# A change to a kernel

A Trainium2 kernel in raw Bass. Each change is traced through the code before it is run; then its result is given, and at the end why.

## The inputs

From the reference program:

~~~python
kernel_name = 'mk_hybrid_d2_jaxref_r8_6a40ac'
~~~

The reference program's inputs, by name, type and shape:

~~~text
L0_attn_a_x: float32 [1, 2048, 128]
L0_attn_a_W_r: float32 [128, 128]
L0_attn_a_W_k: float32 [128, 128]
L0_attn_a_W_v: float32 [128, 128]
L0_attn_a_W_w: float32 [128, 128]
L0_attn_a_W_o: float32 [128, 128]
L0_attn_a_u: float32 [16, 8]
L0_attn_a_tm_r: float32 [128]
L0_attn_a_tm_k: float32 [128]
L0_attn_a_tm_v: float32 [128]
L0_attn_a_tm_w: float32 [128]
L0_attn_a_ln_w: float32 [8]
L0_attn_a_ln_b: float32 [8]
L0_attn_b_W_qkv: float32 [384, 128]
L0_attn_b_W_out: float32 [128, 128]
L0_ffn_Wg: float32 [128, 8]
L0_ffn_bg: float32 [8]
L0_ffn_W1: float32 [8, 128, 256]
L0_ffn_b1: float32 [8, 256]
L0_ffn_W2: float32 [8, 256, 128]
L0_ffn_b2: float32 [8, 128]
L1_attn_a_W_q: float32 [128, 128]
L1_attn_a_W_k: float32 [128, 128]
L1_attn_a_W_v: float32 [128, 128]
L1_attn_a_b_q: float32 [128]
L1_attn_a_b_k: float32 [128]
L1_attn_a_b_v: float32 [128]
L1_attn_b_wq: float32 [128, 1024]
L1_attn_b_wk_down: float32 [128, 64]
L1_attn_b_wv_down: float32 [128, 64]
L1_attn_b_wk_up: float32 [32, 128]
L1_attn_b_wv_up: float32 [32, 128]
L1_attn_b_wo: float32 [1024, 128]
L1_ffn_W1: float32 [128, 512]
L1_ffn_b1: float32 [512]
L1_ffn_W2: float32 [512, 128]
L1_ffn_b2: float32 [128]
L1_ffn_ln_gamma: float32 [128]
L1_ffn_ln_beta: float32 [128]
L1_ffn_Wr: float32 [128, 8]
L1_ffn_br: float32 [8]
~~~

## The kernel

This version passes the check below. Parts that the changes do not touch are left out, as marked.

~~~python
from contextlib import ExitStack
import numpy as np
import concourse.bass as bass
from concourse import mybir
F32 = mybir.dt.float32
BF16 = mybir.dt.bfloat16
I32 = mybir.dt.int32
ALU = mybir.AluOpType
ACT = mybir.ActivationFunctionType
AX = mybir.AxisListType
RADD = bass.bass_isa.ReduceOp.add
P = 128
T = 2048
NT = T // P
CH = 512
NC = T // CH
TPC = CH // P
MASKED = -1.0e30
LOWEST = -3.0e38
# ... lines 20 to 45 left out
class Kernel:
# ... lines 47 to 49 left out
        sb = self.sb
        self.X = sb("X", [P, NT, P])
# ... lines 52 to 60 left out
        self.den_rope = self.cst[:, 3 * P:4 * P]
        self.den_latent = self.cst[:, 4 * P:5 * P]
        self.mask_qk = sb("mask_qk", [P, P], BF16)
        self.mask_kq = sb("mask_kq", [P, P], BF16)
        self.identb = sb("identb", [P, P], BF16)
        self.onesb = sb("onesb", [P, P], BF16)
        self.eps = sb("eps", [P, 1])
        self.PS = ctx.enter_context(nc.psum_tensor("PS", [P, 8, CH], F32))
    def sb(self, name, shape, dt=F32, ctx=None):
        return (ctx or self.ctx).enter_context(self.nc.sbuf_tensor("sb_" + name, shape, dt))
# ... lines 71 to 73 left out
    def bank(self, b, cols=CH):
        return self.PS[:, b, 0:cols]
N_CST = 5 + 8 + 2
class NormMemory:
    def __init__(self, k):
# ... lines 79 to 82 left out
        self.uses = 0
# ... lines 84 to 88 left out
        self.steps = k.sem("ln_steps")
# ... lines 90 to 97 left out
class RouterMemory:
    def __init__(self, k):
# ... lines 100 to 102 left out
        self.exps = k.sem("router_exps")
        self.steps = k.sem("router_steps")
        self.uses = self.step_count = 0
# ... lines 106 to 109 left out
class LayerNorm(Stage):
    def __init__(self, k, src, dst, dst_t, src_ready, gamma=None, beta=None, banks=(0, 1, 2, 3)):
        self.k, self.src, self.dst, self.dst_t = k, src, dst, dst_t
        self.src_ready, self.gamma, self.beta, self.banks = src_ready, gamma, beta, banks
        self.mem = k.ln_mem
        self.use = self.mem.uses
# ... lines 116 to 122 left out
    def vector(self, v):
        m, first = self.mem, self.use * (NT + 1)
        for c in range(NC):
            for sem, val in self.src_ready(c):
                v.wait_ge(sem, val)
            for n in range(c * TPC, (c + 1) * TPC):
                v.bn_stats(m.stats[:, n, :], self.src[:, n, :]).then_inc(m.steps, 1)
        for n in range(NT):
            v.wait_ge(m.steps, first + n + 1)
# ... lines 132 to 134 left out
        v.reciprocal(m.rstd[:, :], m.sd[:, :]).then_inc(m.steps, 1)
        v.wait_ge(m.steps, first + NT + 1)
# ... lines 137 to 148 left out
    def scalar(self, s):
# ... lines 150 to 152 left out
        for c in range(NC):
            s.wait_ge(m.turned, self.chunk_ready(c))
            out = self.dst_t[:, 1 + c * CH:1 + (c + 1) * CH]
            if self.gamma is None:
                s.activation(out, self.k.bank(self.banks[c]), ACT.Copy).then_inc(m.ready, 1)
# ... lines 158 to 160 left out
class Setup:
    def __init__(self, k):
        self.k = k
        sb = k.sb
# ... lines 165 to 169 left out
        self.steps = k.sem("setup_steps")
# ... lines 171 to 188 left out
        k.wqkvT = sb("wqkvT", [P, 5, P])
        k.woutT = sb("woutT", [P, 4, P])
# ... lines 191 to 197 left out
        sb = lambda n, sh, dt=F32: self.k.sb(n, sh, dt, ctx)
        self.k.wT = sb("wT", [P, 5, P])
        self.k.wvrep = sb("wvrep", [P, 8, P])
        self.rows = sb("rows", [32, P])
# ... lines 202 to 254 left out
    def sync(self, sp):
        sp.dma_start(self.k.X[:, :, :], self.k.d["L0_attn_a_x"][0].rearrange("(n p) d -> p n d", p=P)) \
            .then_inc(self.loaded_x, 16)
        for dst, src in self.loads():
            sp.dma_start(dst, src).then_inc(self.loaded, 16)
# ... lines 260 to 273 left out
    def tensor(self, pe):
        k = self.k
        pe.wait_ge(self.loaded, self.n_loaded)
        pe.wait_ge(self.steps, 1)
        n = 0
        for ins_, _ in self.groups():
# ... lines 280 to 287 left out
        ins = pe.transpose(k.PS[:, n % 2, 64:96], self.rows[:, :], k.cst[0:32, 0:32])
# ... lines 289 to 304 left out
        k, ch = self.k, Chain(v, self.steps)
# ... lines 306 to 312 left out
        for _, out in self.groups():
# ... lines 314 to 346 left out
def split_rows(ch, v, full, rest, part, out, k):
    for r in range(3):
        src = full if r == 0 else rest
# ... lines 350 to 356 left out
class Perturb:
    def __init__(self, k):
        self.k = k
        sb = k.sb
        self.steps = k.sem("perturb_steps")
# ... lines 362 to 380 left out
    def gpsimd(self, g):
        k = self.k
        ch = Chain(g, self.steps)
# ... lines 384 to 391 left out
        for out, src in ((self.a[:, 0, :], k.w1[:, 0, :]), (self.a[:, 1, :], w2), (self.ab[:, :], k.b1[:, 0, :]),
                         (self.ac[:, :], k.b1col[:, 0:1])):
# ... lines 394 to 397 left out
        g.sem_clear(self.steps)
        with g.Fori(0, 31):
# ... lines 400 to 422 left out
            g.sem_clear(self.steps)
        ch = Chain(g, self.steps)
        th = self.found[:, :].bitcast(F32)
        for i, (a, src, out) in enumerate(((self.a[:, 0, :], k.w1[:, 0, :], k.w1[:, 1, :]),
                                           (self.a[:, 1, :], w2, k.w1b[:, 1, :, :].rearrange("p m d -> p (m d)")),
                                           (self.ab[:, :], k.b1[:, 0, :], k.b1[:, 1, :]),
                                           (self.ac[:, :], k.b1col[:, 0:1], k.b1col[:, 1:2]))):
# ... lines 430 to 447 left out
        ch = Chain(v, self.rows_split)
# ... lines 449 to 455 left out
class Rwkv(Stage):
# ... lines 457 to 480 left out
        self.steps = s("steps")
        self.zeroed = s("zeroed")
    def alloc(self, ctx):
        sb = lambda n, sh: self.k.sb("rw_" + n, sh, ctx=ctx)
# ... lines 485 to 497 left out
    def vector(self, v):
# ... lines 499 to 502 left out
        def turn(c):
# ... lines 504 to 508 left out
            before = self.ht[:, bass.ds(c * CH, CH)]
# ... lines 510 to 527 left out
            v.tensor_tensor(self.o[:, :], self.o[:, :], k.bank(6), ALU.add).then_inc(self.o_sb, 1)
            v.wait_ge(self.mean, c + 1)
            v.tensor_tensor(self.oc[:, :], self.o[:, :], k.bank(1), ALU.subtract).then_inc(self.centred, 1)
# ... lines 531 to 541 left out
    def scalar(self, s):
        k = self.k
        s.wait_ge(k.setup.ready, 1)
        def turn(c):
            s.wait_ge(self.gated, c)
            for i, (out, f, kw) in enumerate(((self.r, ACT.Sigmoid, {}), (self.kk, ACT.Copy, {}),
                                              (self.v, ACT.Copy, {}), (self.w, ACT.Sigmoid, {}))):
                s.wait_ge(self.projected, c * 4 + i + 1)
                s.activation(out[:, :], k.bank(i), f, **kw).then_inc(self.taken, 1)
            s.activation(self.ek[:, :], k.bank(1), ACT.Exp, bias=k.vec[:, 4:5]).then_inc(self.taken, 1)
            for j in range(8):
# ... lines 553 to 555 left out
                s.activation(self.vj[:, b, :], k.bank(4 + b), ACT.Copy).then_inc(self.vrep_used[b], 1)
# ... lines 557 to 559 left out
            s.activation(self.sd[:, :], k.bank(2), ACT.Sqrt, bias=k.eps[:, :]).then_inc(self.dev, 1)
        each(s, NC, turn)
    def gpsimd(self, g):
        def turn(c):
            for j in range(8):
# ... lines 565 to 567 left out
                g.wait_ge(self.steps, c * self.STEPS + (3 + j - 1 if j >= 2 else 0))
                g.tensor_tensor(self.kvj[:, b, :], self.kk[:, :], self.vj[:, b, :], ALU.mult).then_inc(self.kv[b], 1)
        each(g, NC, turn)
    def tensor(self, pe):
        k = self.k
        pe.wait_ge(self.ln.ready, self.ln.all_ready)
        def turn(c):
# ... lines 575 to 579 left out
            def values(j):
# ... lines 581 to 588 left out
            pe.matmul(k.bank(0), k.group_sum, self.rk[:, :], start=True, stop=True).then_inc(self.bonus, 1)
# ... lines 590 to 597 left out
            pe.matmul(k.bank(1), k.group_mean, self.o[:, :], start=True, stop=True).then_inc(self.mean, 1)
            pe.wait_ge(self.squared, c + 1)
            pe.matmul(k.bank(2), k.group_mean, self.sq[:, :], start=True, stop=True).then_inc(self.var, 1)
# ... lines 601 to 606 left out
class Experts(Stage):
# ... lines 608 to 620 left out
    def tensor(self, pe):
        k, E, M = self.k, self.E, self.M
        uses = E * M // 4
        for sem, val in [*self.router.banks_free(), *self.needs]:
            pe.wait_ge(sem, val)
        def turn(c):
            x = self.ht[:, bass.ds(1 + c * CH, CH)]
            def hidden(e):
                for m in range(M):
                    b, n = (e * M + m) % 4, (e * M + m) // 4
                    pe.wait_ge(self.hid_used[b], self.hid0 + c * uses + n)
                    pe.matmul(k.bank(b), self.w1(e, m), x, start=True, stop=True).then_inc(self.hid[b], 1)
            def output(e):
# ... lines 634 to 638 left out
                for m in range(M):
                    q, n = (e * M + m) % 4, (e * M + m) // 4
                    pe.wait_ge(self.hid_used[q], self.hid0 + c * uses + n + 1)
# ... lines 642 to 652 left out
    def scalar(self, s):
        k, E, M = self.k, self.E, self.M
        uses = E * M // 4
        for sem, val in self.needs:
            s.wait_ge(sem, val)
        def turn(c):
            for e in range(E):
                s.wait_ge(self.out[e % 2], self.out0 + c * (E // 2) + e // 2)
                for m in range(M):
                    b, n = (e * M + m) % 4, (e * M + m) // 4
                    s.wait_ge(self.hid[b], self.hid0 + c * uses + n + 1)
                    s.activation(self.g[:, e % 2, m, :], k.bank(b), self.func, bias=self.b1(e, m)) \
                        .then_inc(self.hid_used[b], 1)
        each(s, NC, turn)
    def vector(self, v):
        k, E = self.k, self.E
        def turn(c):
            for e in range(E):
# ... lines 671 to 674 left out
                for i in range(TPC):
                    xi = k.X[:, bass.ds(c * TPC + i, 1), :]
# ... lines 677 to 682 left out
        each(v, NC, turn)
    def x_ready(self, c):
        return [(self.ready, self.ready0 + c + 1)]
class Router(Stage):
    def __init__(self, k, name, ht, ln, w, bias, top2):
        self.k, self.ht, self.ln, self.w, self.bias, self.top2 = k, ht, ln, w, bias, top2
        m = k.router_mem
        self.logits, self.shifted, self.exps, self.steps, self.read = m.logits, m.shifted, m.exps, m.steps, m.read
        self.nth, self.step0 = m.uses + 1, m.step_count
        m.uses += 1
# ... lines 693 to 700 left out
    def scalar(self, s):
        m = self.k.router_mem
        s.wait_ge(self.shifted, self.nth)
        s.activation(m.p[:, :, :], m.p[:, :, :], ACT.Exp, scale=0.2 if self.top2 else 1.0).then_inc(self.exps, 1)
    def banks_free(self):
        return [(self.read, self.nth)]
    def vector(self, v):
        k, m, ch = self.k, self.k.router_mem, Chain(v, self.steps, self.step0)
# ... lines 709 to 715 left out
        ch(v.tensor_reduce(m.a[:, :, :], m.p[:, :, :], AX.X, ALU.max))
        v.tensor_tensor(m.p[:, :, :], m.p[:, :, :], col(m.a[:, :, :]), ALU.subtract).then_inc(self.shifted, 1)
        v.wait_ge(self.exps, self.nth)
        ch(v.tensor_reduce(m.a[:, :, :], m.p[:, :, :], AX.X, ALU.add))
        ch(v.reciprocal(m.a[:, :, :], m.a[:, :, :]))
        ch(v.tensor_tensor(m.p[:, :, :], m.p[:, :, :], col(m.a[:, :, :]), ALU.mult))
        if not self.top2:
            ch(v.tensor_copy(k.gates[:, :, 0:1], m.p[:, :, 0:1]))
            ch(v.tensor_reduce(k.gates[:, :, 1:2], m.p[:, :, 1:8], AX.X, ALU.add))
# ... lines 725 to 728 left out
        for r in range(2):
            sel = m.sel[:, r, :, :]
            ch(v.tensor_reduce(m.a[:, :, :], m.left[:, :, :], AX.X, ALU.max))
            ch(v.tensor_tensor(sel, m.left[:, :, :], col(m.a[:, :, :]), ALU.is_equal))
            ch(v.tensor_tensor(sel, sel, order, ALU.mult))
            ch(v.tensor_reduce(m.a[:, :, :], sel, AX.X, ALU.max))
            ch(v.tensor_tensor(sel, sel, col(m.a[:, :, :]), ALU.is_equal))
            if r == 0:
                ch(v.scalar_tensor_tensor(m.left[:, :, :], sel, -2.0, m.left[:, :, :], ALU.mult, ALU.add))
        ch(v.tensor_tensor(m.sel[:, 0, :, :], m.sel[:, 0, :, :], m.sel[:, 1, :, :], ALU.add))
        ch(v.tensor_tensor(m.p[:, :, :], m.p[:, :, :], m.sel[:, 0, :, :], ALU.mult))
        ch(v.tensor_reduce(m.a[:, :, :], m.p[:, :, :], AX.X, ALU.add))
        ch(v.tensor_scalar(m.a[:, :, :], m.a[:, :, :], 1e-9, None, ALU.add))
        ch(v.reciprocal(m.a[:, :, :], m.a[:, :, :]))
# ... lines 743 to 749 stand in the diff
        self.sources, self.blocks, self.rows, self.kheads = sources, blocks, rows, kheads
        self.value_w, self.vheads, self.vdim, self.scale = value_w, vheads, vdim, scale
        self.den, self.wout, self.nb, self.scratch, self.rotate = den, wout, blocks_out, scratch, rotate
        self.NP = 1 + max(b[0] for b in blocks[0])
        s = lambda n: k.sem(name + "_" + n)
        self.filled = s("filled")
        self.table = s("table")
        self.projected = s("projected")
        self.split = s("split")
        self.stored = [s(f"stored{i}") for i in range(len(sources))]
        self.steps = s("steps")
# ... lines 761 to 768 stand in the diff
        self.exps = [s(f"exps{p}") for p in range(2)]
        self.weighted = s("weighted")
        self.moved = s("moved")
        self.normed = s("normed")
        self.ready = s("ready")
        self.units = [(c, kj) for c in range(NC) for kj in range((c + 1) * TPC)]
        self.plan = self.make_plan()
    def alloc(self, ctx):
        sb = lambda n, sh, dt=F32: self.k.sb(self.name + "_" + n, sh, dt, ctx)
# ... lines 778 to 787 stand in the diff
        with ExitStack() as c:
            self.PT = self.k.sb(self.name + "_PT", [P, 2, 4, CH], F32, c)
        with ExitStack() as c:
            self.parts = self.k.sb(self.name + "_parts", [P, 2, 3, CH], BF16, c)
# ... lines 792 to 823 stand in the diff
        q0 = max(0, kj - c * TPC) * P
        return g, c, kj, q0
    def chunk(self, g, c):
        return g * NC + c
    def tensor(self, pe):
        k, ns = self.k, len(self.sources)
        pe.wait_ge(self.ln.ready, self.ln.all_ready)
        def turn(c):
            for i, (w, partner, m) in enumerate(self.sources):
# ... lines 833 to 839 left out
                if partner is not None:
                    ins = pe.matmul(k.PS[0:m, b + 1, :], partner, h, start=True, stop=True)
                ins.then_inc(self.projected, 1)
        each(pe, NC, turn)
        pe.wait_ge(self.filled, 1)
        for c in range(NC):
            pe.wait_ge(self.values, max(0, c - 1))
            for i in range(TPC):
                n = c * TPC + i
                ins = pe.matmul(k.PS[:, 4 + c % 2, i * P:i * P + self.value_w.shape[-1]],
# ... lines 850 to 886 stand in the diff
            pe.wait_ge(self.moved, n + 1)
            return pe.matmul(k.bank(bank), self.den, self.O[:, n % 2, blk, :], start=True, stop=True)
        _, g, c = item
        n = self.chunk(g, c)
        pe.wait_ge(self.normed, self.nb * (n + 1))
        for i in range(TPC):
            for blk in range(self.nb):
# ... lines 894 to 921 stand in the diff
        g, c, kj, q0 = self.unit(u)
# ... lines 923 to 931 stand in the diff
            pe.wait_ge(self.exps[p], u + 1)
        for j in range(4):
            b, p0 = self.o_bank(n, j)
            v = self.V[:, kj, (4 * g + j) if self.vheads > 4 else g, :]
            ins = pe.matmul(k.PS[p0:p0 + self.vdim + 1, b, q0:CH], v, self.PT[:, u % 2, j, q0:CH],
                            start=(kj == 0), stop=(kj == last))
        ins.then_inc(self.weighted, 1)
    def scalar(self, s):
        k, v = self.k, self.vdim
        s.wait_ge(self.filled, 1)
        for c in range(NC):
            s.wait_ge(self.vproj, c + 1)
            s.activation(self.V[:, c * TPC:(c + 1) * TPC, :, 0:v],
                         k.PS[:, 4 + c % 2, :].rearrange("p (n d) -> p n d", n=TPC)[:, :, 0:self.vheads * v]
                         .rearrange("p n (h d) -> p n h d", h=self.vheads), ACT.Copy).then_inc(self.values, 1)
        total = self.NQ * len(self.units)
        for sem in self.stored:
            s.wait_ge(sem, 16 * NC)
        for u in range(total + 1):
            if u < total:
                _, _, _, q0 = self.unit(u)
                if u >= 2:
                    s.wait_ge(self.weighted, u - 1)
                for p in range(2):
                    s.wait_ge(self.scores[p], u + 1)
                    s.activation(self.PT[:, u % 2, 2 * p:2 * p + 2, q0:CH], k.PS[:, 2 * p:2 * p + 2, q0:CH],
                                 ACT.Exp, scale=self.scale).then_inc(self.exps[p], 1)
            if u:
                g, c, kj, _ = self.unit(u - 1)
                if kj == (c + 1) * TPC - 1:
                    n = self.chunk(g, c)
# ... lines 963 to 976 stand in the diff
            ch = Chain(v, self.steps, 3 + c * per)
            if self.rotate:
                v.wait_ge(self.table, 16 * c + 16)
            for i, (w, partner, m) in enumerate(self.sources):
                b = 2 * (i % 2)
                x, y, part = self.x[0:m, :], self.y[0:m, :], self.parts[0:m, i % 2, :, :]
                v.wait_ge(self.projected, c * ns + i + 1)
                if partner is not None:
# ... lines 985 to 993 left out
                ch(v.tensor_copy(part[:, 0, :], x))
                ch(v.tensor_tensor(x, x, part[:, 0, :], ALU.subtract))
                ch(v.tensor_copy(part[:, 1, :], x))
                v.tensor_tensor(part[:, 2, :], x, part[:, 1, :], ALU.subtract).then_inc(self.split, 1)
                v.wait_ge(self.split, c * ns + i + 1)
            assert ch.n == per, ch.n
        each(v, NC, turn)
        ch = Chain(v, self.steps, 3 + NC * per)
        ring = 0
# ... lines 1003 to 1046 stand in the diff
            _, g, c = item
# ... lines 1048 to 1054 stand in the diff
    def stacks(self, g):
        out = []
        qb, kb = self.blocks
        for j in range(4):
            for pas, row, parts, rep, rows in qb:
                out.append(self.stack(self.Q[:, g % 2, j, pas, :], row, parts, rep, rows, *self.q_source(g, j)))
        for j in range(self.kheads):
            for pas, row, parts, rep, rows in kb:
                out.append(self.stack(self.K[:, g % 2, j, pas, :], row, parts, rep, rows, *self.k_source(g, j)))
        return out
    def stack(self, dst, row, parts, rep, rows, src, r0):
        if rep == 1 and len(parts) == 1:
            return dst[row:row + rows, :], self.scratch[src, parts[0], r0:r0 + rows, :]
        if rep > 1:
            return (dst[row:row + rep * rows, :],
                    self.scratch[src, parts[0]:parts[0] + 1, r0:r0 + rows, :].broadcast_to([rep, rows, T]))
        n = len(parts)
        return dst[row:row + n * rows, :], self.scratch[src, 0:n, r0:r0 + rows, :]
# ... lines 1073 to 1077 left out
    def stack_dmas(self):
        return 4 * len(self.blocks[0]) + self.kheads * len(self.blocks[1])
    def sync(self, sp):
        ns = len(self.sources)
        if self.rotate:
            sp.wait_ge(self.ln.ready, self.ln.all_ready)
        for c in range(NC):
            if self.rotate:
                sp.wait_ge(self.split, c * ns)
                sp.dma_start(self.tab[:, :, :], self.k.d["rotation"][:, :, c * CH:(c + 1) * CH]).then_inc(self.table, 16)
            for i, (w, partner, m) in enumerate(self.sources):
                sp.wait_ge(self.split, c * ns + i + 1)
                sp.dma_start(self.scratch[i, :, 0:m, c * CH:(c + 1) * CH].rearrange("a p t -> p a t"),
# ... lines 1091 to 1107 stand in the diff
        s = lambda n: k.sem(name + "_" + n)
        self.projected = s("projected")
        self.q_ready = s("q_ready")
        self.k_ready = s("k_ready")
        self.vproj = s("vproj")
        self.values = s("values")
        self.tile = s("tile")
        self.scores = s("scores")
        self.maxima = s("maxima")
        self.exps = s("exps")
        self.turned = s("turned")
        self.moved = s("moved")
        self.weighted = s("weighted")
        self.added = s("added")
        self.steps = s("steps")
        self.scale = float(P ** -0.5)
    def alloc(self, ctx):
        sb = lambda n, sh, dt=F32: self.k.sb(self.name + "_" + n, sh, dt, ctx)
# ... lines 1126 to 1131 left out
        self.neg = sb("neg", [P, 2])
        self.sum = sb("sum", [P, 2])
        self.rec = sb("rec", [P, 2])
    def tensor(self, pe):
        k = self.k
        pe.wait_ge(self.ln.ready, self.ln.all_ready)
        def turn(c):
            pe.wait_ge(self.q_ready, c)
            pe.wait_ge(self.k_ready, c)
            for i in range(2):
                ins = pe.matmul(k.bank(i), k.w3[:, i, :], k.HT[:, bass.ds(1 + c * CH, CH)], start=True, stop=True)
            ins.then_inc(self.projected, 1)
        each(pe, NC, turn)
        for c in range(NC):
            if c >= 2:
                pe.wait_ge(self.values, c - 1)
# ... lines 1148 to 1154 left out
        pe.wait_ge(self.values, NC)
        def scores(i, b):
            pe.wait_ge(self.tile, i + 1)
            pe.wait_ge(self.exps, i)
            for c in range(NC):
                ins = pe.matmul(k.bank(c), self.qi[:, b, :], self.kT[:, c * CH:(c + 1) * CH], start=True, stop=True)
            ins.then_inc(self.scores, 1)
        def weigh(i, b):
            pe.wait_ge(self.exps, i + 1)
            for q in range(NC):
                if q < 2:
                    pe.wait_ge(self.moved, i * NC)
                else:
                    pe.wait_ge(self.moved, i * NC + q - 1)
# ... lines 1169 to 1173 left out
            for n in range(NT):
                if n % TPC == 0:
                    pe.wait_ge(self.moved, i * NC + n // TPC + 1)
                ins = pe.matmul(k.PS[:, 6 + b, 0:P], self.pT[:, n, :], self.v[:, n, :],
                                start=(n == 0), stop=(n == NT - 1))
            ins.then_inc(self.weighted, 1)
        scores(0, 0)
        def turn(t):
            scores(2 * t + 1, 1)
            weigh(2 * t, 0)
            scores(2 * t + 2, 0)
            weigh(2 * t + 1, 1)
        each(pe, NT // 2 - 1, turn)
# ... lines 1187 to 1189 left out
    def scalar(self, s):
        k = self.k
        def turn(c):
# ... lines 1193 to 1197 left out
        def tile(i, b):
            s.activation(self.qi[:, b, :], self.qT[:, bass.ds(i * P, P)], ACT.Copy).then_inc(self.tile, 1)
        def exps(i, b):
            s.wait_ge(self.maxima, i + 1)
            s.activation(self.pr[:, b, :], k.PS[:, 0:NC, :].rearrange("p c n -> p (c n)"), ACT.Exp,
                         bias=self.neg[:, b:b + 1], scale=self.scale, accum_out=self.sum[:, b:b + 1]) \
                .then_inc(self.exps, 1)
        def move(i, b):
            for q in range(NC):
                s.wait_ge(self.turned, i * NC + q + 1)
                if q == 0:
                    s.wait_ge(self.weighted, i)
                s.activation(self.pT[:, q * TPC:(q + 1) * TPC, :],
                             k.bank(4 + q % 2).rearrange("p (n d) -> p n d", n=TPC), ACT.Copy) \
                    .then_inc(self.moved, 1)
# ... lines 1213 to 1215 left out
        def turn(t):
# ... lines 1217 to 1226 left out
    def vector(self, v):
        k = self.k
        def turn(c):
# ... lines 1230 to 1233 left out
        for c in range(NC):
            v.wait_ge(self.vproj, c + 1)
            v.tensor_tensor(self.v[:, c * TPC:(c + 1) * TPC, :],
                            k.bank(4 + c % 2).rearrange("p (n d) -> p n d", n=TPC),
                            k.bv[:, :].rearrange("p (a d) -> p a d", a=1).broadcast_to([P, TPC, P]), ALU.add) \
                .then_inc(self.values, 1)
        def maxima(i, b, first=0):
            v.wait_ge(self.scores, i + 1)
            v.tensor_reduce(self.neg[:, b:b + 1], k.PS[:, 0:NC, :].rearrange("p c n -> p (c n)"), AX.X, ALU.max,
                            negate=True).then_inc(self.steps, 1)
            v.wait_ge(self.steps, first + 2 * i)
            v.tensor_scalar(self.neg[:, b:b + 1], self.neg[:, b:b + 1], self.scale, None, ALU.mult) \
                .then_inc(self.maxima, 1)
        def add(i, b):
            v.wait_ge(self.weighted, i + 1)
            v.reciprocal(self.rec[:, b:b + 1], self.sum[:, b:b + 1]).then_inc(self.steps, 1)
            v.wait_ge(self.steps, 2 * i + 3)
            xi = k.X[:, bass.ds(i, 1), :].rearrange("p a d -> p (a d)")
            v.scalar_tensor_tensor(xi, k.PS[:, 6 + b, 0:P], self.rec[:, b:b + 1], xi, ALU.mult, ALU.add) \
                .then_inc(self.added, 1)
        maxima(0, 0, first=1)
        def turn(t):
            maxima(2 * t + 1, 1)
            add(2 * t, 0)
            maxima(2 * t + 2, 0)
            add(2 * t + 1, 1)
        each(v, NT // 2 - 1, turn)
        maxima(NT - 1, 1)
        add(NT - 2, 0)
        i = NT - 1
        v.wait_ge(self.weighted, i + 1)
        v.reciprocal(self.rec[:, 1:2], self.sum[:, 1:2]).then_inc(self.steps, 1)
        v.wait_ge(self.steps, 2 * NT)
        v.scalar_tensor_tensor(k.X[:, i, :], k.PS[:, 7, 0:P], self.rec[:, 1:2], k.X[:, i, :], ALU.mult, ALU.add) \
# ... lines 1268 to 1272 left out
def constants():
    c = np.zeros((P, CST_COLS), np.float32)
    r = np.arange(P)
    c[:, 0:P] = np.eye(P)
    same = (r[:, None] // 8 == r[None, :] // 8).astype(np.float32)
# ... lines 1278 to 1283 left out
    c[:, 13 * P:14 * P] = np.where(r[None, :] > r[:, None], MASKED, 0.0)
    c[:, 14 * P:15 * P] = np.where(r[:, None] > r[None, :], MASKED, 0.0)
    c[:, CST_ORDER:] = 8 - np.arange(8)
    return c
def rotation():
    freqs = (np.float32(1.0) / np.float32(10000.0) ** (np.arange(0, 8, 2, dtype=np.float32) / np.float32(8))) \
        .astype(np.float32)
    ang = np.outer(freqs, np.arange(T, dtype=np.float32)).astype(np.float32)
    p = np.arange(P)
    a = ang[(p % 8) // 2]
    sign = np.where(p % 2 == 0, -1.0, 1.0).astype(np.float32)[:, None]
    return np.ascontiguousarray(np.stack([np.cos(a), sign * np.sin(a)], axis=1).astype(np.float32))
# ... lines 1296 to 1302 left out
def build(nc, d, upto=8, start=0):
    with ExitStack() as ctx:
# ... lines 1305 to 1309 left out
        def norm():
            ln = LayerNorm(k, k.X, k.H, k.HT, x_ready)
            stages.append(ln)
# ... lines 1313 to 1316 left out
            e = Experts(k, name, ln.dst_t, ln, r, lambda e, m: k.w0[:, e, m * P:(m + 1) * P],
                        lambda e, m: k.w0b[:, e, m, :], lambda e, m: k.b0[:, e, m:m + 1], k.seed0, ACT.Gelu, 8, 2)
            with ExitStack() as arena:
                e.alloc(arena)
            stages.extend([r, e])
            return e.x_ready
        def rope_attention():
# ... lines 1324 to 1330 stand in the diff
            stages.append(a)
            return a.x_ready
        def rwkv():
            ln = norm()
            rw = Rwkv(k, ln.dst_t, ln)
            with ExitStack() as arena:
                k.setup.alloc(arena)
                rw.alloc(arena)
            stages.append(rw)
# ... lines 1340 to 1343 left out
        def full_attention():
# ... lines 1345 to 1348 left out
            stages.append(a)
            return a.x_ready
        def experts1(name, first):
            with ExitStack() as arena:
# ... lines 1353 to 1355 left out
                if first:
                    stages.append(PerturbedRows(perturb))
# ... lines 1358 to 1366 left out
        def latent_attention():
# ... lines 1368 to 1372 left out
            a = CausalHeads(k, "latent", ln, 2, sources + [(k.wkv[:, :, :].rearrange("p a l -> p (a l)"), None, P)], (qb, kb), 96, 1,
                            k.wkv[:, 1, :], 2, 32, float(P ** -0.5), k.den_latent, k.wy, 2, d["latent_parts"], False)
            with ExitStack() as arena:
                a.alloc(arena)
            stages.append(a)
# ... lines 1378 to 1386 left out
        def _(sp):
            k.setup.sync(sp)
            for s in stages:
                s.sync(sp)
            for c in range(NC):
                for sem, val in x_ready(c):
                    sp.wait_ge(sem, val)
                sp.dma_start(out[:, c * TPC:(c + 1) * TPC, :], k.X[:, c * TPC:(c + 1) * TPC, :]) \
                    .then_inc(stored, 16)
            sp.wait_ge(stored, 16 * NC)
        @block.gpsimd
        def _(g):
# ... lines 1399 to 1404 left out
        def _(pe):
# ... lines 1406 to 1409 left out
        def _(act):
# ... lines 1411 to 1413 left out
        def _(v):
# ... lines 1415 to 1434 left out
~~~

## The check

Each version is built for the chip and then run in the instruction-level simulator with its race detector on. The run must end, and the outputs must be finite and agree with the reference within bounds. A version can fail by a data race, a semaphore race, a deadlock, NaN or inf, wrong values, a read of memory that it has not written, or a refusal by the build. The simulator fills memory that was never written with NaN and refuses most reads of bytes that still belong to an earlier tile.

## Change 1, to the kernel above

~~~diff
--- before.py
+++ after.py
@@ -743,7 +743,7 @@
         ch(v.tensor_tensor(k.gates[:, :, :], m.p[:, :, :], col(m.a[:, :, :]), ALU.mult))
         assert ch.n == 22, ch.n
 class CausalHeads(Stage):
-    LAG = 5
+    AHEAD = 3
     def __init__(self, k, name, ln, quads, sources, blocks, rows, kheads, value_w, vheads, vdim, scale, den, wout,
                  blocks_out, scratch, rotate):
         self.k, self.name, self.ln, self.NQ = k, name, ln, quads
@@ -761,8 +761,9 @@
         self.vproj = s("vproj")
         self.values = s("values")
         self.stacked = [s(f"stacked{b}") for b in range(2)]
-        self.ring_full = [s(f"ring_full{b}") for b in range(2)]
-        self.ring_free = [s(f"ring_free{b}") for b in range(2)]
+        self.R = 4 - blocks_out
+        self.ring_full = [s(f"ring_full{b}") for b in range(self.R)]
+        self.ring_free = [s(f"ring_free{b}") for b in range(self.R)]
         self.maxima = s("maxima")
         self.max_rows = [s(f"max_rows{b}") for b in range(2)]
         self.scores = [s(f"scores{p}") for p in range(2)]
@@ -778,10 +779,10 @@
         self.Q = sb("Q", [P, 2, 4, self.NP, T], BF16)
         self.K = sb("K", [P, 2, self.kheads, self.NP, T], BF16)
         self.V = sb("V", [P, NT, self.vheads, self.vdim + 1])
-        self.mp = sb("mp", [P, 4, NT, NC])
-        self.neg = sb("neg", [P, 2, NT])
-        self.negp = sb("negp", [P, 2, 3, NT], BF16)
-        self.negT = sb("negT", [3 * NT, 2, P], BF16)
+        self.mp = sb("mp", [P, 2, NC, 4, TPC])
+        self.neg = sb("neg", [P, 2, 4, TPC])
+        self.negp = sb("negp", [P, 2, 4, 3, TPC], BF16)
+        self.negT = sb("negT", [3 * 4 * TPC, 2, P], BF16)
         self.O = sb("O", [P, 2, self.nb, CH])
         self.On = sb("On", [P, 2, self.nb, CH])
         self.rec = sb("rec", [P, CH])
@@ -792,32 +793,62 @@
             self.x = self.k.sb(self.name + "_x", [P, CH], F32, c)
             self.y = self.k.sb(self.name + "_y", [P, CH], F32, c)
             self.tab = self.k.sb(self.name + "_tab", [P, 2, CH], F32, c)
+    def chunk_maxima(self, g, c):
+        items = []
+        for i in range(TPC):
+            for kc in range(c + 1):
+                share = 1 if kc < c else TPC // (i + 1)
+                items += [("max", g, c, i, kc, tuple(range(j, j + share))) for j in range(0, 4, share)]
+        return items
     def make_plan(self):
-        def maxima(g):
-            items = []
-            for j in range(4):
-                mine = [("max", g, j, i, kc) for i in range(NT) for kc in range(i // TPC + 1)]
-                if j:
-                    mine.insert(6, ("turn", g, j - 1))
-                items += mine
-            return items + [("turn", g, 3)]
         n = len(self.units)
-        steps = [[] for _ in range(self.NQ * n + 4)]
+        total = self.NQ * n
+        items, due = [], []
         for g in range(self.NQ):
-            if g + 1 < self.NQ:
-                items = maxima(g + 1)
-                slots = n - self.LAG - 1
-                for i, it in enumerate(items):
-                    steps[g * n + self.LAG + i * slots // len(items)].append(it)
+            for c in range(NC):
+                items += self.chunk_maxima(g, c)
+                due.append((g * n + self.units.index((c, 0)), len(items)))
+        first = due[0][1]
+        rate = max((d - first) / (u - self.AHEAD) for u, d in due[1:])
+        steps = [[] for _ in range(total + 5)]
+        turn_at = dict((d, (i // NC, i % NC)) for i, (u, d) in enumerate(due))
+        pending = []
+        up_front = [(None, it) for it in items[:first]] + [(None, ("turn", 0, 0))]
+        done = first
+        for u in range(total):
+            mine = steps[u]
+            want = min(len(items), first + int(np.ceil(rate * (u + 1))))
+            while done < want:
+                mine.append(items[done])
+                done += 1
+                if done in turn_at:
+                    pending.append([2, turn_at[done]])
+                else:
+                    for p in pending:
+                        p[0] -= 1
+                while pending and (pending[0][0] <= 0 or done == len(items)):
+                    mine.append(("turn",) + pending.pop(0)[1])
+        for g in range(self.NQ):
             for c in range(NC):
                 end = g * n + self.units.index((c, (c + 1) * TPC - 1))
                 steps[end + 2] += [("sum", g, c, b) for b in range(self.nb)]
                 steps[end + 3] += [("out", g, c)]
-        plan = [(None, it) for it in maxima(0)]
-        for u, items in enumerate(steps):
-            plan.append((u, None))
-            plan += [(None, it) for it in items]
+        plan = up_front
+        for u, mine in enumerate(steps):
+            a, b = (len(mine) + 3) // 4, (len(mine) + 1) // 2
+            ring = lambda part: [(None, it) for it in part]
+            if u < total:
+                plan.append((u, "scores0"))
+            plan += ring(mine[:a])
+            if u < total:
+                plan.append((u, "scores1"))
+            plan += ring(mine[a:b])
+            if 1 <= u <= total:
+                plan.append((u - 1, "weighted"))
+            plan += ring(mine[b:])
         return plan
+    def ring_bank(self, ring):
+        return ring % self.R, ring // self.R
     def unit(self, u):
         g, i = divmod(u, len(self.units))
         c, kj = self.units[i]
@@ -850,37 +881,40 @@
                                 k.HT[:, 1 + n * P:1 + (n + 1) * P], self.value_w, start=True, stop=True)
             ins.then_inc(self.vproj, 1)
         ring = 0
-        done = 0
         for u, item in self.plan:
-            if u is not None:
-                if u < self.NQ * len(self.units):
-                    self.pe_scores(pe, u)
-                if 1 <= u <= self.NQ * len(self.units):
-                    self.pe_weighted(pe, u - 1)
-                continue
-            b = ring % 2
-            pe.wait_ge(self.ring_free[b], ring // 2)
-            self.pe_item(pe, item, 6 + b).then_inc(self.ring_full[b], 1)
-            ring += 1
+            if item == "scores0":
+                self.pe_scores(pe, u, 0)
+            elif item == "scores1":
+                self.pe_scores(pe, u, 1)
+            elif item == "weighted":
+                self.pe_weighted(pe, u)
+            else:
+                b, uses = self.ring_bank(ring)
+                pe.wait_ge(self.ring_free[b], uses)
+                self.pe_item(pe, item, 4 + self.nb + b).then_inc(self.ring_full[b], 1)
+                ring += 1
     def pe_item(self, pe, item, bank):
         k, kind = self.k, item[0]
         if kind == "max":
-            _, g, j, i, kc = item
+            _, g, c, i, kc, heads = item
             pe.wait_ge(self.stacked[g % 2], 16 * self.stack_dmas * (g // 2 + 1))
-            w = min(CH, (i + 1) * P - kc * CH)
-            diag = kc == i // TPC
-            ins = pe.matmul(k.PS[:, bank, 0:w], self.Q[0:self.rows, g % 2, j, 0, i * P:(i + 1) * P],
-                            self.K[0:self.rows, g % 2, j % self.kheads, 0, kc * CH:kc * CH + w],
-                            start=True, stop=not diag)
-            if diag:
-                ins = pe.matmul(k.PS[:, bank, w - P:w], k.identb[:, :], k.mask_qk[:, :], start=False, stop=True)
+            w = CH if kc < c else (i + 1) * P
+            q0 = c * CH + i * P
+            for x, j in enumerate(heads):
+                at = x * w
+                ins = pe.matmul(k.PS[:, bank, at:at + w], self.Q[0:self.rows, g % 2, j, 0, q0:q0 + P],
+                                self.K[0:self.rows, g % 2, j % self.kheads, 0, kc * CH:kc * CH + w],
+                                start=True, stop=kc < c)
+                if kc == c:
+                    ins = pe.matmul(k.PS[:, bank, at + w - P:at + w], k.identb[:, :], k.mask_qk[:, :],
+                                    start=False, stop=True)
             return ins
         if kind == "turn":
-            _, g, j = item
-            n = 4 * g + j
+            _, g, c = item
+            n = self.chunk(g, c)
             pe.wait_ge(self.maxima, n + 1)
-            return pe.transpose(k.PS[:, bank, :].bitcast(BF16)[0:3 * NT, 0:P],
-                                self.negp[:, n % 2, :, :].rearrange("p r n -> p (r n)"), k.identb[:, :])
+            return pe.transpose(k.PS[:, bank, :].bitcast(BF16)[0:3 * 4 * TPC, 0:P],
+                                self.negp[:, n % 2, :, :, :].rearrange("p j r i -> p (j r i)"), k.identb[:, :])
         if kind == "sum":
             _, g, c, blk = item
             n = self.chunk(g, c)
@@ -894,28 +928,28 @@
                 ins = pe.matmul(k.PS[:, bank, i * P:(i + 1) * P], self.On[:, n % 2, blk, i * P:(i + 1) * P],
                                 self.wout[:, g * self.nb + blk, :], start=(blk == 0), stop=(blk == self.nb - 1))
         return ins
-    def pe_scores(self, pe, u):
+    def pe_scores(self, pe, u, p):
         k = self.k
         g, c, kj, q0 = self.unit(u)
-        for b in range(2):
-            pe.wait_ge(self.max_rows[b], 16 * 2 * (g + 1))
+        n = self.chunk(g, c)
+        if p == 0 and kj == 0:
+            pe.wait_ge(self.max_rows[n % 2], 16 * 4 * (n // 2 + 1))
         if u == 0:
             pe.wait_ge(self.split, NC * len(self.sources))
-        for p in range(2):
-            pe.wait_ge(self.exps[p], u)
-            for j in (2 * p, 2 * p + 1):
-                diag = kj >= c * TPC
-                for m in range(self.NP):
-                    r = self.rows + (3 if m == 0 else 0)
-                    ins = pe.matmul(k.PS[:, j, q0:CH], self.K[0:r, g % 2, j % self.kheads, m, kj * P:(kj + 1) * P],
-                                    self.Q[0:r, g % 2, j, m, c * CH + q0:(c + 1) * CH],
-                                    start=(m == 0), stop=(m == self.NP - 1 and not diag))
-                if diag:
-                    ins = pe.matmul(k.PS[:, j, q0:q0 + P], k.identb[:, :], k.mask_kq[:, :], start=False, stop=True)
-            ins.then_inc(self.scores[p], 1)
+        pe.wait_ge(self.exps[p], u)
+        for j in (2 * p, 2 * p + 1):
+            diag = kj >= c * TPC
+            for m in range(self.NP):
+                r = self.rows + (3 if m == 0 else 0)
+                ins = pe.matmul(k.PS[:, j, q0:CH], self.K[0:r, g % 2, j % self.kheads, m, kj * P:(kj + 1) * P],
+                                self.Q[0:r, g % 2, j, m, c * CH + q0:(c + 1) * CH],
+                                start=(m == 0), stop=(m == self.NP - 1 and not diag))
+            if diag:
+                ins = pe.matmul(k.PS[:, j, q0:q0 + P], k.identb[:, :], k.mask_kq[:, :], start=False, stop=True)
+        ins.then_inc(self.scores[p], 1)
     def o_bank(self, n, j):
         if self.nb == 1:
-            return 4 + n % 2, 32 * j
+            return 4, 32 * j
         return 4 + j // 2, 64 * (j % 2)
     def pe_weighted(self, pe, u):
         k = self.k
@@ -923,9 +957,8 @@
         n = self.chunk(g, c)
         last = (c + 1) * TPC - 1
         if kj == 0:
-            before = n - 1 if self.nb == 1 else n
-            if before > 0:
-                pe.wait_ge(self.moved, before)
+            if n > 0:
+                pe.wait_ge(self.moved, n)
         if u == 0:
             pe.wait_ge(self.values, NC)
         for p in range(2):
@@ -963,14 +996,13 @@
                     s.wait_ge(self.weighted, u)
                     if n >= 2:
                         s.wait_ge(self.normed, self.nb * (n - 1))
-                    b = 4 + n % 2 if self.nb == 1 else 4
-                    s.activation(self.O[:, n % 2, :, :], k.PS[:, b:b + self.nb, :], ACT.Copy).then_inc(self.moved, 1)
+                    s.activation(self.O[:, n % 2, :, :], k.PS[:, 4:4 + self.nb, :], ACT.Copy).then_inc(self.moved, 1)
     def vector(self, v):
         k, ch, ns = self.k, Chain(v, self.steps), len(self.sources)
         v.wait_ge(self.ln.ready, self.ln.all_ready)
         ch(v.memset(self.K[:, :, :, 0, :], 1.0))
         ch(v.memset(self.V[:, :, :, self.vdim:self.vdim + 1], 1.0))
-        ch(v.memset(self.mp[:, :, :, :], LOWEST))
+        ch(v.memset(self.Q[64:self.rows, :, :, 0, :], 0.0))
         v.memset(k.PS[:, 4:6, :], 0.0).then_inc(self.filled, 1)
         per = sum((3 if partner is not None else 1) + 3 for _, partner, _ in self.sources)
         def turn(c):
@@ -1003,44 +1035,51 @@
         for u, item in self.plan:
             if u is not None:
                 continue
-            b = ring % 2
-            v.wait_ge(self.ring_full[b], ring // 2 + 1)
-            self.dve_item(v, ch, item, 6 + b, ring)
+            b, uses = self.ring_bank(ring)
+            v.wait_ge(self.ring_full[b], uses + 1)
+            self.dve_item(v, ch, item, 4 + self.nb + b, ring)
             ring += 1
-    def turned_at(self, g, j):
-        items = [it for _, it in self.plan if it is not None]
-        return items.index(("turn", g, j))
+    def turned_at(self, g, c):
+        items = [it for u, it in self.plan if u is None]
+        return items.index(("turn", g, c))
     def dve_item(self, v, ch, item, bank, ring):
-        k, kind, free = self.k, item[0], self.ring_free[ring % 2]
+        k, kind = self.k, item[0]
+        b, uses = self.ring_bank(ring)
+        free = self.ring_free[b]
         if kind == "max":
-            _, g, j, i, kc = item
-            w = min(CH, (i + 1) * P - kc * CH)
-            v.tensor_reduce(self.mp[:, j, i, kc:kc + 1], k.PS[:, bank, 0:w], AX.X, ALU.max).then_inc(free, 1)
-            if (i, kc) == (NT - 1, NC - 1):
-                n = 4 * g + j
-                neg, part = self.neg[:, n % 2, :], self.negp[:, n % 2, :, :]
-                v.wait_ge(free, ring // 2 + 1)
-                v.wait_ge(self.ring_free[1 - ring % 2], (ring + 1) // 2)
-                ch(v.tensor_reduce(neg, self.mp[:, j, :, :], AX.X, ALU.max, negate=True))
+            _, g, c, i, kc, heads = item
+            n = self.chunk(g, c)
+            w = CH if kc < c else (i + 1) * P
+            v.tensor_reduce(self.mp[:, n % 2, kc, heads[0]:heads[-1] + 1, i],
+                            k.PS[:, bank, 0:len(heads) * w].rearrange("p (h k) -> p h k", h=len(heads)), AX.X, ALU.max) \
+                .then_inc(free, 1)
+            if (i, kc, heads[-1]) == (TPC - 1, c, 3):
+                neg, part = self.neg[:, n % 2, :, :], self.negp[:, n % 2, :, :, :]
+                for back in range(self.R):
+                    if ring >= back:
+                        b, uses = self.ring_bank(ring - back)
+                        v.wait_ge(self.ring_free[b], uses + 1)
+                ch(v.tensor_reduce(neg, self.mp[:, n % 2, 0:c + 1, :, :].rearrange("p k j i -> p j i k"), AX.X, ALU.max,
+                                   negate=True))
                 if n >= 2:
-                    v.wait_ge(self.max_rows[n % 2], 16 * (n // 2))
-                ch(v.tensor_copy(part[:, 0, :], neg))
-                ch(v.tensor_tensor(neg, neg, part[:, 0, :], ALU.subtract))
-                ch(v.tensor_copy(part[:, 1, :], neg))
-                v.tensor_tensor(part[:, 2, :], neg, part[:, 1, :], ALU.subtract).then_inc(self.maxima, 1)
+                    v.wait_ge(self.max_rows[n % 2], 16 * 4 * (n // 2))
+                ch(v.tensor_copy(part[:, :, 0, :], neg))
+                ch(v.tensor_tensor(neg, neg, part[:, :, 0, :], ALU.subtract))
+                ch(v.tensor_copy(part[:, :, 1, :], neg))
+                v.tensor_tensor(part[:, :, 2, :], neg, part[:, :, 1, :], ALU.subtract).then_inc(self.maxima, 1)
         elif kind == "turn":
-            _, g, j = item
-            n = 4 * g + j
+            _, g, c = item
+            n = self.chunk(g, c)
             if n >= 2:
-                v.wait_ge(self.max_rows[n % 2], 16 * (n // 2))
-            v.tensor_copy(self.negT[:, n % 2, :], k.PS[:, bank, :].bitcast(BF16)[0:3 * NT, 0:P]).then_inc(free, 1)
+                v.wait_ge(self.max_rows[n % 2], 16 * 4 * (n // 2))
+            v.tensor_copy(self.negT[:, n % 2, :], k.PS[:, bank, :].bitcast(BF16)[0:3 * 4 * TPC, 0:P]).then_inc(free, 1)
         elif kind == "sum":
             _, g, c, blk = item
             n = self.chunk(g, c)
             if self.nb * n + blk:
                 v.wait_ge(self.normed, self.nb * n + blk)
             v.reciprocal(self.rec[:, :], k.bank(bank)).then_inc(free, 1)
-            v.wait_ge(free, ring // 2 + 1)
+            v.wait_ge(free, uses + 1)
             v.tensor_tensor(self.On[:, n % 2, blk, :], self.O[:, n % 2, blk, :], self.rec[:, :], ALU.mult) \
                 .then_inc(self.normed, 1)
         else:
@@ -1048,7 +1087,7 @@
             xc = k.X[:, c * TPC:(c + 1) * TPC, :]
             v.tensor_tensor(xc, xc, k.bank(bank).rearrange("p (n d) -> p n d", n=TPC), ALU.add).then_inc(free, 1)
             if g == self.NQ - 1:
-                v.wait_ge(free, ring // 2 + 1)
+                v.wait_ge(free, uses + 1)
                 v.sem_inc(self.ready, 1)
     def x_ready(self, c):
         return [(self.ready, c + 1)]
@@ -1091,17 +1130,23 @@
                              self.parts[0:m, i % 2, :, :]).then_inc(self.stored[i], 16)
         for sem in self.stored:
             sp.wait_ge(sem, 16 * NC)
+        sp.wait_ge(self.filled, 1)
+        self.load_stacks(sp, 0)
+        self.load_stacks(sp, 1)
         for g in range(self.NQ):
-            if g >= 2:
-                sp.wait_ge(self.weighted, (g - 1) * len(self.units))
-            for dst, src in self.stacks(g):
-                sp.dma_start(dst, src).then_inc(self.stacked[g % 2], 16)
-            for j in range(4):
-                ring = self.turned_at(g, j)
-                sp.wait_ge(self.ring_free[ring % 2], ring // 2 + 1)
-                n = 4 * g + j
-                sp.dma_start(self.Q[self.rows:self.rows + 3, g % 2, j, 0, :],
-                             self.negT[:, n % 2, :]).then_inc(self.max_rows[n % 2], 16)
+            for c in range(NC):
+                if c == NC - 1 and 2 <= g + 1 < self.NQ:
+                    sp.wait_ge(self.weighted, g * len(self.units))
+                    self.load_stacks(sp, g + 1)
+                n = self.chunk(g, c)
+                b, uses = self.ring_bank(self.turned_at(g, c))
+                sp.wait_ge(self.ring_free[b], uses + 1)
+                for j in range(4):
+                    sp.dma_start(self.Q[self.rows:self.rows + 3, g % 2, j, 0, c * CH:(c + 1) * CH],
+                                 self.negT[3 * TPC * j:3 * TPC * (j + 1), n % 2, :]).then_inc(self.max_rows[n % 2], 16)
+    def load_stacks(self, sp, g):
+        for dst, src in self.stacks(g):
+            sp.dma_start(dst, src).then_inc(self.stacked[g % 2], 16)
 class FullHead(Stage):
     def __init__(self, k, name, ln):
         self.k, self.name, self.ln = k, name, ln
@@ -1324,7 +1369,7 @@
             ln = norm()
             blocks = ([(0, 24 * a, [a], 3, 8) for a in range(3)], [(0, 24 * a, [0, 1, 2], 1, 8) for a in range(3)])
             a = CausalHeads(k, "rope", ln, 4, [(k.wqkvT[:, i, :], k.wqkvT[:, 3 + i, :], P) for i in range(2)],
-                            blocks, 72, 4, k.wqkvT[:, 2, :], 16, 8, float(8 ** -0.5), k.den_rope, k.woutT, 1,
+                            blocks, 96, 4, k.wqkvT[:, 2, :], 16, 8, float(8 ** -0.5), k.den_rope, k.woutT, 1,
                             d["rope_parts"], True)
             with ExitStack() as arena:
                 a.alloc(arena)
~~~

### Trace

1. Hunks in the diff's order.
- `LAG = 5` becomes `AHEAD = 3`.
- `ring_full`/`ring_free` become lists of `R = 4 - blocks_out` (rope 3, latent 2).
- `mp`, `neg`, `negp`, `negT` are reshaped to be per (group, chunk), doubled by n % 2.
- `make_plan` is rewritten: maxima per chunk, spread by `rate`; the plan now holds "scores0", "scores1", "weighted" and ring items. `ring_bank` is added.
- The PE loop, `pe_item`, `pe_scores` and `o_bank` change; ring banks are `4 + nb + b`, and rope O uses bank 4 only.
- The `moved` waits and the O copy lose the two-bank form.
- The memset of `mp` becomes a memset of `Q[64:rows]`.
- `dve_item` changes: waits on all ring banks, and 64 per chunk on `max_rows`.
- `sync` gets a `filled` wait, loads stacks 0 and 1 up front, later stacks at chunk 3 of the group before, and issues four row DMAs per chunk.
- Rope `rows` goes from 72 to 96.

2. Banks. Rope has nb = 1, R = 3: scores 0-3, O bank 4, ring 5-7. Latent has nb = 2, R = 2: O 4-5, ring 6-7. All are disjoint and within 8. `if n > 0: pe.wait_ge(self.moved, n)` covers reuse of the single O bank. That closes.

3. Shapes of a max item. Diagonal i = 0 has share 4, w = 128, 512 columns; i = 1 has share 2, w = 256, 512 columns; i = 2 has share 1, w = 384; i = 3 has share 1, w = 512. Each stays in one bank. The Trainium skill's PSUM page says that a first matmul clears the written bits of its whole bank, not the data. Does head 1's `start=True` damage head 0? Head 0's mask matmul comes before it in the loop, so its group is finished and nothing accumulates there again. The reduce writes `mp[:, n % 2, kc, heads[0]:heads[-1] + 1, i]`, matching the h axis. The final reduce over `0:c + 1` reads only written slots.

4. Padding rows. Rope stacks fill rows 0-71. Rows 72-95 of Q are zeroed by `v.memset(self.Q[64:self.rows, :, :, 0, :], 0.0)`, and K holds 1.0 there, so the products are 0. Do the stack DMAs over rows 64-71 race with the memset? `sp.wait_ge(self.filled, 1)` precedes `load_stacks`, and `filled` is raised by the memset after it. The number of `ch` calls there is still three, matching `Chain(v, self.steps, 3 + c * per)`. `Chain` itself is left out. On the printed lines this holds.

5. `max_rows` counts. Chunk n adds 4 × 16 on `max_rows[n % 2]`; the reader waits `16 * 4 * (n // 2 + 1)`. Chunk n + 2's rows follow its turn, whose copy first waits `16 * 4 * (n // 2)` in its own n, so the earlier four have fully landed. That closes. `negT` has 48 rows and the slice `3*TPC*j : 3*TPC*(j+1)` gives 12 rows in (r, i) order for three Q rows of 512, which matches.

6. Now the plan, for rope: NQ = 4, NC = 4, TPC = 4. Units per group are 4 + 8 + 12 + 16 = 40, total 160. The diagonal of a chunk gives 1 + 2 + 4 + 4 = 11 items; each earlier kc gives 4 items for each of four i, so 16 per kc. Chunks have 11, 27, 43 and 59 items, 140 per group, 560 in all. `due` starts (0, 11), (4, 38), (12, 81), (24, 140), (40, 151).

7. `first` = 11. `rate = max((d - first) / (u - self.AHEAD) ...)`: for (4, 38) it is 27 / 1 = 27; for (12, 81) it is 70 / 9 = 7.8; for (24, 140) it is 129 / 21 = 6.1; for (40, 151) it is 140 / 37 = 3.8. Later points are lower. The maximum is 27, taken from the very first interval and applied to every unit.

8. `want = min(560, 11 + ceil(27 * (u + 1)))`. At u = 0 it is 38, at u = 4 it is 146, at u = 8 it is 254, at u = 9 it is 281, and 560 is reached at u = 20. So every maximum of all four groups is planned in the first 21 of 160 units. Group 2's items have indices 280 to 419, so index 280, the first of ("max", 2, 0, ...), falls in `steps[9]`.

9. Can PE run that item at unit 9? It executes `pe.wait_ge(self.stacked[g % 2], 16 * self.stack_dmas * (g // 2 + 1))`, for g = 2: `stacked[0]` at twice one load. The visible body of `stack_dmas` gives 4 × 3 + 4 × 3 = 24 DMAs for rope, so 768 is needed. `load_stacks(sp, 0)` gives 384; `load_stacks(sp, 1)` goes to `stacked[1]`.

10. Who supplies the second 384? Sync, at g = 1, c = 3: `if c == NC - 1 and 2 <= g + 1 < self.NQ`, then `sp.wait_ge(self.weighted, g * len(self.units))`, that is `weighted` at 40, then `load_stacks(sp, 2)`. `weighted` is raised only in `pe_weighted`, once per unit, on PE.

11. PE's position at that item: in step 9 it has issued "scores0" and "scores1" for unit 9, and "weighted" for unit 8 (placed before `mine[b:]`; item 280 is the last maximum of the step and lies in that part). So `weighted` can reach at most 9. The remaining 31 increments stand behind the blocked wait in PE's program. PE waits for `stacked[0]` = 768, sync waits for `weighted` = 40, and neither can move.

12. Could something else raise either semaphore? The only writers of `stacked` are in `load_stacks`, called for 0, 1 and in this branch. `weighted` has one increment. PE follows its plan in program order and no other engine runs these items. The old plan put group g + 1's maxima within group g's units and its sync waited `(g - 1) * len(self.units)`, so group 2 was met after unit 40. The new rate removes that property while the load still depends on it.

13. Is there an earlier stop? Chunk 2's split waits for chunk 0's 64 counts; turn (0, 0) is in `up_front`, and sync issues its four DMAs. Turn (0, 1) follows two items after chunk 1's maxima, long before chunk 3's. Sync proceeds through chunks (0, 0) to (1, 2) without needing `weighted`. PE therefore reaches item 280. Latent has NQ = 2, so the branch never runs and it escapes this cycle; rope does not.

14. Other candidates: `mp`, `neg` and `negp` are rewritten behind the `ch` waits and the `max_rows` waits, and the row DMAs touch only chunk columns of Q that no running scores read. No earlier race shows on these lines. The certain fault, on every schedule, is the cycle of steps 9 to 11 in rope attention: the forecast is that the run stops with PE waiting on `stacked[0]` and sync waiting on `weighted`.

Verdict before the run: it deadlocks (chance of passing: 3 in 100).

### Result

The version failed with a data race.

~~~text
PsumBankConflict: PSUM bank conflict (core 0): PE WRITE(PS) and the earlier Activation READ(PS) both use PSUM bank 5, partitions 0-31, and nothing orders them: the earlier instruction is Activation instruction #144 and engine PE is only synchronized with Activation instructions through #142.
Prior Instruction I-9727 : ACT Activation wait:S[rope_vproj]>=4 out=[dt.float32@sb_rope_V_set+1728:[[2304, 128], [9, 64], [1, 8]]] in=[dt.float32@PS_set+2560:[[4096, 128], [1, 512]], 0, 1, 0] func=ActivationFunctionType.Copy  update:S[rope_values]++1
Current Instruction I-1304 :  PE Matmult wait:S[rope_stacked0]>=384 out=[dt.float32@PS_set+2560:[[4096, 128], [1, 128]]] in=[dt.bfloat16@sb_rope_K_set:[[16384, 96], [1, 128]], dt.bfloat16@sb_rope_Q_set:[[16384, 96], [1, 128]]] start_tensor_calc=True stop_tensor_calc=False tile_size=(128, 128) tile_position=(0, 0) 
~~~

## Trying a fix

The message's prior instruction waits `rope_vproj` >= 4, so it is the values copy of c = 3, reading `4 + c % 2` = bank 5. The PE matmul, waiting `rope_stacked0` >= 384, writes PS+2560, which is 5 x 512, also bank 5: a 128-column maximum of the up-front ring. Ring bank `4 + self.nb + b` starts at 5 for rope; the old ring used 6 and 7. PE waits for `values` = NC only in `pe_weighted` at u = 0, after those items. PE must wait before its first ring item, leaving the rope layout intact. Separately, the deadlock of trace steps 8 to 11 stands behind this race: `rate` = 27 plans group 2 in step 9, while its load needs `weighted` = 40. Pacing each chunk by its own deadline removes that.

~~~diff
--- before.py
+++ after.py
@@ -810,5 +810,5 @@
                 due.append((g * n + self.units.index((c, 0)), len(items)))
         first = due[0][1]
-        rate = max((d - first) / (u - self.AHEAD) for u, d in due[1:])
+        at, counts = [u - self.AHEAD for u, _ in due], [d for _, d in due]
         steps = [[] for _ in range(total + 5)]
         turn_at = dict((d, (i // NC, i % NC)) for i, (u, d) in enumerate(due))
@@ -818,5 +818,5 @@
         for u in range(total):
             mine = steps[u]
-            want = min(len(items), first + int(np.ceil(rate * (u + 1))))
+            want = int(np.ceil(np.interp(u, at, counts)))
             while done < want:
                 mine.append(items[done])
@@ -882,4 +882,5 @@
             ins.then_inc(self.vproj, 1)
         ring = 0
+        pe.wait_ge(self.values, NC)
         for u, item in self.plan:
             if item == "scores0":
~~~

The values copies depend on no ring item, so the early wait ends and orders all reads of bank 5. Interpolation finishes each chunk's maxima three units ahead of its scores. Group 2 starts in step 62, after `weighted` can reach 40, and group 3 in step 102, after 80. The tightest turn needs two later items: 11 items over 16 units give them by step 23, before unit 24. A further hidden fault in the new layout is the remaining risk. Chance of passing: 79 in 100.

The patched version passed the check.

The run confirms the early `values` wait and the new pacing together, in the simulator and not on a chip; neither hunk ran alone, and no run showed the deadlock. The patch cures the race by real order. It gives up overlap of the first ring items with the last value copies, which latent, with ring banks 6 and 7, did not need to lose. It also drops the single rate. The wait at `u == 0` is now redundant.

## Why change 1 failed

The deciding rule comes from the message and the Trainium skill's PSUM page: a TensorE write and a ScalarE read of one bank and quadrant must be ordered, whichever columns they touch. On these lines the old ring `6 + b` gave the order by place: banks 4 and 5 were first rewritten by `pe_weighted`, after its wait for `values`. The `stacked` wait cannot stand in for it, since sync gets there through `stored`, `split` and `filled`, never `values`.

For the planned deadlock the rule is that an engine must not wait for a load that itself waits for increments standing later in that engine's program.

By that page a run on the chip would go wrong if they overlap: `PSUM_COLLISION` and wrong reads. Without any overlap in time the order still matters: if the matmul writes columns 0 to 127 of bank 5 before the copy reads them, `V` takes scores in place of values. How often timing would allow either was not tested.

The trace in hindsight. Step 2 went wrong. "All are disjoint and within 8" listed scores, O and ring banks but not the value projection, `k.PS[:, 4 + c % 2, ...]`. Listing every user of banks 4 to 7, then asking which wait stands between the last `values` copy and ring 0, would have shown the gap. Step 14 repeats the miss: "No earlier race shows" overlooks the first ring item. In step 7, "Later points are lower" holds against 27 but not against the 3.8 it follows: (64, 280) gives 269 / 61 = 4.4. The maximum of 27 is not affected.

The cycle of steps 7 to 12 recounts correctly from the code, but the run of change 1 ended at the race before reaching it, so the forecast of a stop named the wrong failure. The patched version has no such cycle: `np.interp` puts item 280 in step 62, behind the 40 `weighted` increments that sync needs to load group 2, and item 420 in step 102, behind the 80 for group 3. No run had the early wait with the old rate, so the deadlock rests on the recount.

To carry over. When a change moves a ring onto new PSUM banks, list every earlier phase that uses those banks, and check for each bank that the last access of those phases is ordered before the ring's first write to that bank. When it also moves work earlier, check that no load this work waits for depends on later work of the same engine.
